# A change to a kernel

A Trainium2 kernel in raw Bass. Each change is traced through the code before it is run; then its result is given, and at the end why.

## The inputs

From the reference program:

~~~python
kernel_name = 'mk_recurrent_d1_jaxref_r4_5720d6'
~~~

The reference program's inputs, by name, type and shape:

~~~text
L0_attn_x: float32 [2, 2048, 256]
L0_attn_Ws: float32 [16, 256]
L0_attn_bs: float32 [16]
L0_attn_Wi: float32 [16, 256]
L0_attn_bi: float32 [16]
L0_attn_Wo: float32 [256, 16]
L0_attn_bo: float32 [256]
L0_attn_Wg: float32 [256, 256]
L0_attn_bg: float32 [256]
L0_attn_ln_w: float32 [256]
L0_attn_ln_b: float32 [256]
L0_attn_A: float32 [16, 16]
L0_ffn_input_ids: int32 [2, 128]
L0_ffn_gate_w: float32 [16, 256]
L0_ffn_gate_b: float32 [16]
L0_ffn_w13: float32 [16, 256, 256]
L0_ffn_w2: float32 [16, 256, 128]
L0_ffn_w13_s: float32 [256, 256]
L0_ffn_w2_s: float32 [256, 128]
~~~

## The kernel

This version passes the check below. Parts that the changes do not touch are left out, as marked.

~~~python
import concourse.bass as bass
from concourse import mybir
from contextlib import ExitStack
import numpy as np
class Counter:
    def __init__(self, handle, unit=1):
        self.handle, self.unit, self.value = handle, unit, 0
    def give(self):
        self.value += self.unit
        return self, self.value
class Queue:
    def __init__(self, counter):
        self.steps, self.counter = [], counter
    def do(self, make, *marks, counter=None, quiet=False):
        mark = None if quiet else (counter or self.counter).give()
        self.steps.append((make, marks, mark))
        return mark
    def emit(self, engine):
        reached = {}
        for make, marks, mark in self.steps:
# ... lines 21 to 27 left out
def recurrent_gated_moe(nc: bass.Bass, x, w13t, w2t, router_wt, router_b, gate_wt, gate_b_row, state_wt, input_wt,
                        state_b, input_b, rec_at, out_wt, out_b_row, ln_w, ln_b, out, x_parts_dram, y_dram, ys_dram):
# ... lines 30 to 32 left out
    P = 128
    T, D = x.shape
    KD = D // P
    NT = T // P
    E = router_wt.shape[2]
    N = rec_at.shape[0]
    F = w2t.shape[0]
    TOPK = 4
    ROUTE_SCALE = 2.5
    EPS = 1e-5
    BT = 4
    NB = NT // BT
    BW = BT * P
    G = P // N
    L = 16
    C = BW // L
    SEQS = 2
    XS, WS = 16.0, 64.0
    DESCALE = 1.0 / (XS * WS)
    NBLK = T * TOPK // P + E
    NPAIR = NBLK // 2
    WG, W2 = KD * 2 * F, D
    WE = 2 * WG + 2 * W2
    STAGES = 4
    SPLIT3 = ((0, 0), (0, 1), (1, 0))
    ctx = ExitStack()
    with ctx:
        def sb(name, shape, dt=f32):
            return ctx.enter_context(nc.sbuf_tensor(name, shape, dt))
        def sem(name, unit=1):
            return Counter(ctx.enter_context(nc.semaphore(name)), unit)
# ... lines 64 to 66 left out
        w_shared = sb("w_shared", [P, WE], f16)
        w_stage = sb("w_stage", [P, STAGES, WG + W2])
        xT = sb("xT", [P, 2, KD, T], f16)
        xn_f = sb("xn_f", [P, BT, D])
        xn_parts = sb("xn_parts", [P, 2, BT, 2, D], f16)
        zn_f = sb("zn_f", [P, BT, D])
        zn_parts = sb("zn_parts", [P, BT, 2, D], f16)
        zT = sb("zT", [P, 2, KD, BW], f16)
# ... lines 75 to 87 left out
        lnw_sb = sb("lnw_sb", [P, KD])
        lnb_sb = sb("lnb_sb", [P, KD])
        router_f = sb("router_f", [P, KD, E])
        router_p = sb("router_p", [P, 2, KD, E], f16)
        router_bias = sb("router_bias", [P, E])
        gate_p = sb("gate_p", [P, 2, KD, D], f16)
        state_pad = sb("state_pad", [P, 2, KD, 2 * P - N], f16)
# ... lines 95 to 99 left out
        H = [sb(f"H{i}", [P, C, L]) for i in range(2)]
# ... lines 101 to 110 left out
        h_parts = sb("h_parts", [P, 2, 2, 2, F], f16)
# ... lines 112 to 126 left out
        chosen_before = scratch_of((NB + 1) * E // 2, "p (b e) -> p b e", dt=f16, e=E)
# ... lines 128 to 159 left out
        def stage_of(width, pattern=None, **dims):
            v = stages[:, used[0]:used[0] + width]
            used[0] += width
            assert used[0] <= STAGES * (WG + W2)
            return v.rearrange(pattern, **dims) if pattern else v
        gate_f = stage_of(KD * D, "p (k d) -> p k d", k=KD)
        state_f = stage_of(2 * KD * N, "p (i k n) -> p i k n", i=2, k=KD)
        state_rep = stage_of(KD * G * N, "p (k g n) -> p k g n", k=KD, g=G)
        state_sum = stage_of(KD * N, "p (k n) -> p k n", k=KD)
        state_w = stage_of(KD * N, "p (k n) -> p k n", k=KD)
# ... lines 170 to 172 left out
        sh_silu = xn_parts[:, 0, 0:2, :, :].rearrange("p b i d -> p (b i d)").bitcast(f32)
        sh_h = xn_parts[:, 0, 2:4, :, :].rearrange("p b i d -> p (b i d)").bitcast(f32)
        sh_parts = xn_parts[:, 1, 0:2, :, :].rearrange("p b i d -> p b (i d)")
        sh_y = xn_f[:, :, :].rearrange("p (s b) d -> p s b d", s=2)
# ... lines 177 to 182 left out
        XG_RING, YS_RING = 6, 4
        xT_flat = xT[:, :, :, :].rearrange("p i k t -> p (i k t)")
# ... lines 185 to 190 left out
        FIN_RING = 8
        fin_ring = w_all[:, :, :].rearrange("p e w -> p (e w)")[:, 0:FIN_RING * 2 * (TOPK + 1) * D].bitcast(f32)\
            .rearrange("p (r k d) -> p r k d", r=FIN_RING, k=TOPK + 1)
        bank = [ctx.enter_context(nc.psum_tensor(f"bank{i}", [P, 512], f32)) for i in range(8)]
        s_pe, s_act, s_dve, s_pool = sem("pe_done"), sem("act_done"), sem("dve_done"), sem("pool_done")
        pe, act, dve, pool, sync = Queue(s_pe), Queue(s_act), Queue(s_dve), Queue(s_pool), Queue(None)
        def load(dst, src, name, *marks, queue=None):
            return (queue or sync).do(lambda e: e.dma_start(dst, src), *marks, counter=sem(name, 16))
# ... lines 199 to 221 left out
        for j, cmp in enumerate((ALU.is_ge, ALU.is_gt)):
# ... lines 223 to 236 left out
        s_bd = sem("rec_in", 16)
        for g in range(G):
            rec_in = sync.do(lambda e, g=g: e.dma_start(rec_bd[g * N:(g + 1) * N, g * N:(g + 1) * N], rec_at), z[3],
                             counter=s_bd)
        r_hi = dve.do(lambda e: e.tensor_scalar(router_p[:, 0, :, :], router_f[:, :, :], WS, None, ALU.mult), router_in)
        r_lo = dve.do(lambda e: e.scalar_tensor_tensor(out=router_p[:, 1, :, :], in0=router_f[:, :, :], scalar=WS,
                                                       in1=router_p[:, 0, :, :], op0=ALU.mult, op1=ALU.subtract), r_hi)
        stage_free, w_ready, staged = [()] * STAGES, {}, {}
        s_w13 = [sem(f"w13_in{i}", 16) for i in range(STAGES)]
        s_w2 = [sem(f"w2_in{i}", 16) for i in range(STAGES)]
        ORDER_E = (E, *range(E))
        def load_weights(n):
            e_idx, i = ORDER_E[n], n % STAGES
            staged[n] = (
                sync.do(lambda q: q.dma_start(stage[i][:, 0:WG], w13t[:, e_idx, :]), *stage_free[i], counter=s_w13[i]),
                sync.do(lambda q: q.dma_start(stage[i][:, WG:WG + W2], w2t[:, e_idx, :]), *stage_free[i], counter=s_w2[i]))
        def split_weights(n):
            e_idx, st = ORDER_E[n], stage[n % STAGES]
            dst = w_shared[:, :] if e_idx == E else w_all[:, e_idx, :]
            marks = []
            for hi, lo, src in ((dst[:, 0:WG], dst[:, WG:2 * WG], st[:, 0:WG]),
                                (dst[:, 2 * WG:2 * WG + W2], dst[:, 2 * WG + W2:WE], st[:, WG:WG + W2])):
                w = act.do(lambda q, src=src: q.activation(src, src, ACT.Copy, scale=WS), *staged[n])
                h = act.do(lambda q, hi=hi, src=src: q.activation(hi, src, ACT.Copy), w)
                marks.append(pool.do(lambda q, hi=hi, lo=lo, src=src: q.tensor_tensor(lo, src, hi, ALU.subtract), h))
            stage_free[n % STAGES], w_ready[e_idx] = (marks[1],), (h, marks[1])
            if n + STAGES <= E:
# ... lines 264 to 270 stand in the diff
            for n in range(q * SB, (q + 1) * SB):
                st = dve.do(lambda e, n=n: e.bn_stats(stats[:, n, :], x_sb[:, n, :]), x_in[n // XL])
            for n in range(q * SB, (q + 1) * SB):
                mv = dve.do(lambda e, n=n: e.bn_aggr(mean_var[:, n, :], stats[:, n, :]), st)
            v = mean_var[:, r, 1]
            a = dve.do(lambda e: e.tensor_scalar(var2[:, 0, r], v, 1.0, EPS, ALU.mult, ALU.add), mv)
            b = dve.do(lambda e: e.tensor_scalar(var2[:, 1, r], v, 1.0 + EPS, EPS * EPS, ALU.mult, ALU.add), mv)
            stats_of[q] = act.do(lambda e: e.activation(root2[:, :, r], var2[:, :, r], ACT.Sqrt), a, b)
        def norm_scale(q):
            r = slice(q * SB, (q + 1) * SB)
            y = dve.do(lambda e: e.reciprocal(rstd2[:, :, r], root2[:, :, r]), stats_of[q])
            y = dve.do(lambda e: e.tensor_tensor(newton[:, :, r], rstd2[:, :, r], rstd2[:, :, r], ALU.mult), y)
            y = dve.do(lambda e: e.tensor_tensor(newton[:, :, r], newton[:, :, r], var2[:, :, r], ALU.mult), y)
            y = dve.do(lambda e: e.tensor_scalar(newton[:, :, r], newton[:, :, r], -0.5 * XS, 1.5 * XS, ALU.mult, ALU.add), y)
            rstd_ready.append(dve.do(lambda e: e.tensor_tensor(rstd2[:, :, r], rstd2[:, :, r], newton[:, :, r], ALU.mult), y))
        TP = [bank[0], bank[1]]
        tp = {"n": 0, "free": [(), ()]}
        def transposed(src_of, dst, ready, engine, *extra):
            s = tp["n"] % 2
            tb = TP[s][:, :].bitcast(f16)
            for j in range(2 * BT):
                t = pe.do(lambda e, j=j: e.transpose(tb[:, j * P:(j + 1) * P], src_of(j), ident_h[:, :]),
                          idh, *ready, *tp["free"][s], quiet=j < 2 * BT - 1)
            view = tb.rearrange("p (k t) -> p k t", k=KD) if len(dst.shape) == 3 else tb
            copy = (lambda e: e.activation(dst, view, ACT.Copy)) if engine is act else (lambda e: e.tensor_copy(dst, view))
            ev = engine.do(copy, t, *extra)
            tp["free"][s], tp["n"] = (ev,), tp["n"] + 1
            return t, ev
        ROUTE = [bank[2], bank[7]]
        parts_free, xf_free, xT_ready, xp_out, xn_made = [(), ()], [(), ()], {}, [], {}
        s_xp = [sem(f"x_parts_out{i}", 16) for i in range(2)]
        xp_view = x_parts_dram.rearrange("(n p) (i d) -> p n i d", p=P, i=2)
        def x_norm(b):
            ready, s = rstd_ready[b * BT // SB], b % 2
            xf = (xn_f, zn_f)[s]
            for i in range(BT):
                nx = dve.do(lambda e, n=b * BT + i, i=i: e.tensor_scalar(xf[:, i, :], x_sb[:, n, :], mean_var[:, n, 0:1],
                                                                         rstd2[:, 0, n:n + 1], ALU.subtract, ALU.mult),
                            ready, *xf_free[s])
            xh = act.do(lambda e: e.activation(xn_parts[:, s, :, 0, :], xf[:, :, :], ACT.Copy), nx, *parts_free[s])
            xl = pool.do(lambda e: e.tensor_tensor(xn_parts[:, s, :, 1, :], xf[:, :, :], xn_parts[:, s, :, 0, :],
                                                   ALU.subtract), xh, *parts_free[s])
            xf_free[s], xn_made[b] = (xl,), (xh, xl)
            xp_out.append(sync.do(lambda e: e.dma_start(xp_view[:, b * BT:(b + 1) * BT, :, :], xn_parts[:, s, :, :, :]), xl,
                                  counter=s_xp[s]))
        def x_transpose(b):
            s, made = b % 2, []
            for part in range(2):
                t, ev = transposed(lambda j, part=part: xn_parts[:, s, j % BT, part, (j // BT) * P:(j // BT + 1) * P],
                                   xT[:, part, :, b * BW:(b + 1) * BW], (xn_made[b][part],), dve if part else act)
                made.append(ev)
            parts_free[s] = (t, xp_out[b])
            xT_ready[b] = tuple(made)
        R, RANK = {"scored": {}}, bank[3]
        def route_batch(b):
            cols = slice(b * BT * E, (b + 1) * BT * E)
            order = [(pa, pw, k) for k in range(KD) for pa in range(2) for pw in range(2)]
            for n in range(b * BT, (b + 1) * BT):
                for j, (pa, pw, k) in enumerate(order):
                    rt = pe.do(lambda e, n=n, j=j, pa=pa, pw=pw, k=k:
                               e.matmul(ROUTE[b % 2][:, n * E:(n + 1) * E], xT[:, pa, k, n * P:(n + 1) * P],
                                        router_p[:, pw, k, :], start=j == 0, stop=j == len(order) - 1),
                               *xT_ready[b], r_lo, *R["scored"].get(b - 2, ()), quiet=j < len(order) - 1)
            R["sc"] = act.do(lambda e: e.activation(scores[:, :, :].rearrange("p n e -> p (n e)")[:, cols], ROUTE[b % 2][:, cols],
                                                    ACT.Sigmoid, scale=DESCALE), rt)
# ... lines 336 to 349 left out
                iota_e[:, None, :].to_broadcast([P, BT * TOPK, E]), ALU.is_equal), m, iotas[1])
            def add(out_, a, c, *marks):
                return dve.do(lambda e: e.tensor_tensor(out_, a, c, ALU.add), *marks)
            m = add(chosen_2[:, :, :, :], chosen[:, r, 0:2, :], chosen[:, r, 2:4, :], m)
            any_ = add(chosen_any[:, r, :], chosen_2[:, :, 0, :], chosen_2[:, :, 1, :], m)
            m = add(chosen_2[:, 0:2, 0, :], chosen_any[:, first:first + 2, :], chosen_any[:, first + 2:first + 4, :], any_)
            m = add(chosen_batch if b else chosen_before[:, 1, :], chosen_2[:, 0, 0, :], chosen_2[:, 1, 0, :], m)
            if b:
                m = add(chosen_before[:, b + 1, :], chosen_before[:, b, :], chosen_batch, m)
            R["before", b + 1], R["any", b] = m, any_
        def rank_batch(b):
            first = b * BT
            out_of = RANK[:, first * E:(first + BT) * E]
            pe.do(lambda e: e.matmul(out_of, before_h[:, :], chosen_any[:, first:first + BT, :].rearrange("p n e -> p (n e)"),
                                     start=True, stop=False), R["any", b], before_ready, quiet=True)
            if b:
                pe.do(lambda e: e.matmul(out_of.rearrange("p (t e) -> p t e", e=E), ones_h[:, :],
                                         chosen_before[:, b:b + 1, :].to_broadcast([P, BT, E]), start=False, stop=False),
                      R["before", b], ones_ready[2], quiet=True)
            for i in range(BT - 1):
                R["rank"] = pe.do(lambda e, i=i: e.matmul(
# ... lines 371 to 384 stand in the diff
                route_batch(b - 2)
            if b < NB:
                split_weights(b)
            if 0 <= b - 4 < NB:
# ... lines 389 to 436 stand in the diff
                      R["before", NB])
            m = dve.do(lambda e: e.tensor_scalar(count_i[0:E, 0:1], SMALL[0:E, 0:1], float(P - 1), None, ALU.add), c)
            m = dve.do(lambda e: e.tensor_scalar(count_i[0:E, 1:2], count_i[0:E, 0:1], 7, None,
                                                 ALU.arith_shift_right), m)
            m = dve.do(lambda e: e.tensor_copy(nblk_f[0:E, :], count_i[0:E, 1:2]), m)
            nb = dve.do(lambda e: e.tensor_copy(nblk_h[0:E, :], nblk_f[0:E, 0:1].to_broadcast([E, P])), m)
            pe.do(lambda e: e.matmul(SMALL[:, 32:32 + E], nblk_h[0:E, :], tri_h[:, 1, :], start=True, stop=True), nb,
                  tri_ready, quiet=True)
            be = pe.do(lambda e: e.matmul(SMALL[0:E, 64:65], tri_h[:, 0, :], nblk_h[0:E, 0:1], start=True, stop=True))
            bs = dve.do(lambda e: e.tensor_copy(blk_start[:, :], SMALL[:, 32:32 + E]), be)
            be = dve.do(lambda e: e.tensor_copy(blk_end[0:E, :], SMALL[0:E, 64:65]), be)
            R["slot_e"] = dve.do(lambda e: e.scalar_tensor_tensor(
                out=slot_e[:, :, :], in0=blk_start[:, None, :].to_broadcast([P, NT, E]), scalar=float(P),
                in1=RANK[:, :].rearrange("p (n e) -> p n e", e=E), op0=ALU.mult, op1=ALU.add), bs, R["rank"])
            d = dve.do(lambda e: e.tensor_scalar(ended[0:E, :], iota_blk[0:E, :], blk_end[0:E, 0:1], None, ALU.is_ge), be)
            R["eb"] = pe.do(lambda e: e.matmul(SMALL[0:1, 128:128 + NBLK], ones_col[0:E, :], ended[0:E, :], start=True,
                                               stop=True), d, ones_ready[0])
        def pick(dst, src, ready):
            m = dve.do(lambda e: e.tensor_tensor(picked[:, :, :, :], chosen[:, :, :, :],
                                                 src[:, :, None, :].to_broadcast([P, NT, TOPK, E]), ALU.mult), ready)
# ... lines 457 to 466 left out
        def table_tile(n):
# ... lines 468 to 470 left out
            hi = dve.do(lambda e: e.tensor_tensor(hi_hot[:, r, :, :], iota_4[:, :, :], each(slot_hi, NBLK), ALU.is_equal),
                        R["slots"], iotas[0], *hot_free[r])
            lo = dve.do(lambda e: e.tensor_tensor(lo_hot[:, r, :, :], iota_4[:, 0:P, :], each(slot_lo, P), ALU.is_equal),
                        R["slots"], *hot_free[r])
            lo = dve.do(lambda e: e.tensor_tensor(lo_hot[:, r, :, :], lo_hot[:, r, :, :], each(entry_h, P), ALU.mult), lo,
                        entry_ready)
            for k in range(TOPK):
                m = pe.do(lambda e, k=k: e.matmul(TABLE[:, 0:NBLK], lo_hot[:, r, :, k], hi_hot[:, r, :, k],
                                                  start=n == 0 and k == 0, stop=n == NT - 1 and k == TOPK - 1),
                          hi, lo, quiet=k < TOPK - 1)
            hot_free[r] = (m,)
            R["table"] = m
        def finish_table():
            m = dve.do(lambda e: e.tensor_copy(rows_f[:, :], TABLE[:, 0:NBLK]), R["table"])
            a = dve.do(lambda e: e.scalar_tensor_tensor(out=empty[:, :], in0=rows_f[:, :], scalar=0.0, in1=pad_row[:, :],
                                                        op0=ALU.is_equal, op1=ALU.mult), m, iotas[3])
# ... lines 487 to 496 left out
        def pick_weights(i):
            q = NT // 4
            r = slice(i * q, (i + 1) * q)
            m = dve.do(lambda e: e.tensor_tensor(picked[:, r, :, :], chosen[:, r, :, :],
                                                 scores[:, r, None, :].to_broadcast([P, q, TOPK, E]), ALU.mult), R["table"])
# ... lines 502 to 504 left out
        def route_weights():
# ... lines 506 to 508 left out
            m = dve.do(lambda e: e.tensor_tensor(topk_w[:, :, :], topk_w[:, :, :],
                                                 norm[:, :, None].to_broadcast([P, NT, TOPK]), ALU.mult), m)
            R["weights"] = dve.do(lambda e: e.tensor_scalar(topk_w[:, :, :], topk_w[:, :, :], ROUTE_SCALE / WS, None,
                                                            ALU.mult), m)
        MID = P - N
        def load_small():
            free = tuple(m for marks in stage_free for m in marks)
            gate_in = load(gate_f, gate_wt, "gate_in", *free)
            state_in = load(state_f[:, 0, :, :], state_wt, "state_in", *free)
            input_in = load(state_f[:, 1, :, :], input_wt, "input_in", *free)
            gb_in = load(bias_in[:, 0, :], gate_b_row, "gb_in", *free)
            ob_in = load(bias_in[:, 1, :], out_b_row, "ob_in", *free)
            R["small"] = (gate_in, state_in, input_in, gb_in, ob_in)
        def state_weights():
# ... lines 523 to 525 left out
            srep = dve.do(lambda e: e.tensor_copy(state_rep[:, :, :, :],
                                                  state_sum[:, :, None, :].to_broadcast([P, KD, G, N])), ssum)
            for k in range(KD):
                sw = dve.do(lambda e, k=k: e.tensor_scalar(state_w[:, k, :], state_sum[:, k, :], lnw_sb[:, k:k + 1], WS,
                                                           ALU.mult, ALU.mult), ssum, lnw_in)
            hi = dve.do(lambda e: e.tensor_copy(state_pad[:, 0, :, MID:P], state_w[:, :, :]), sw, z[4])
            R["state_w"] = dve.do(lambda e: e.tensor_tensor(state_pad[:, 1, :, MID:P], state_w[:, :, :],
                                                            state_pad[:, 0, :, MID:P], ALU.subtract), hi)
            for k in range(KD):
                mm = pe.do(lambda e, k=k: e.matmul(SMALL[:, 0:1], state_rep[:, k, :, :].rearrange("p g n -> p (g n)"),
                                                   lnb_sb[:, k:k + 1], start=k == 0, stop=k == KD - 1), srep, lnb_in, R["experts"])
# ... lines 537 to 539 left out
        def bias_weights():
            gate_in, _, _, gb_in, ob_in = R["small"]
            for k in range(KD):
                mm = pe.do(lambda e, k=k: e.matmul(TABLE[0:1, 0:D], lnb_sb[:, k:k + 1], gate_f[:, k, :], start=k == 0,
                                                   stop=k == KD - 1), gate_in, lnb_in, R["tokens"], R["rows"])
            b0 = dve.do(lambda e: e.tensor_tensor(bias_f[:, 0, :], bias_in[:, 0, :], TABLE[0:1, 0:D], ALU.add), gb_in, mm)
            R["bias_0"] = b0
            b1 = dve.do(lambda e: e.tensor_scalar(bias_f[:, 0, :], bias_f[:, 0, :], 1.0 / DESCALE, None, ALU.mult), b0)
            last = dve.do(lambda e: e.tensor_scalar(bias_f[:, 1, :], bias_in[:, 1, :], 1.0 / DESCALE, None, ALU.mult),
                          ob_in)
            s_br = sem("bias_rows_in", 16)
            for j in range(3):
                part = dve.do(lambda e, j=j: e.tensor_copy(bias_part[:, j, :, :], bias_f[:, :, :]), b1, last)
                if j < 2:
                    last = dve.do(lambda e, j=j: e.tensor_tensor(bias_f[:, :, :], bias_f[:, :, :], bias_part[:, j, :, :],
                                                                 ALU.subtract), part)
                R["bias_rows"] = sync.do(lambda e, j=j: e.dma_start(bias_rows[j:j + 1, :, :], bias_part[:, j, :, :]), part,
                                         counter=s_br)
            R["gate_bias_product"] = mm
        def gate_weights():
            mm = R["gate_bias_product"]
            for k in range(KD):
                gw = dve.do(lambda e, k=k: e.tensor_scalar(gate_f[:, k, :], gate_f[:, k, :], lnw_sb[:, k:k + 1], WS,
                                                           ALU.mult, ALU.mult), mm, lnw_in)
            hi = dve.do(lambda e: e.tensor_copy(gate_p[:, 0, :, :], gate_f[:, :, :]), gw)
            R["gate_w"] = dve.do(lambda e: e.tensor_tensor(gate_p[:, 1, :, :], gate_f[:, :, :], gate_p[:, 0, :, :],
                                                           ALU.subtract), hi)
        U, GATE = bank[6], bank[7]
        Z = {"f": xf_free[1], "parts": (), "T": (), "gate": ()}
        gate_ready = {}
        def z_norm(b):
            ready = rstd_ready[b * BT // SB]
            for i in range(BT):
                Z["zn"] = dve.do(lambda e, n=b * BT + i, i=i: e.tensor_scalar(
                    zn_f[:, i, :], x_sb[:, n, :], mean_var[:, n, 0:1], rstd2[:, 1, n:n + 1], ALU.subtract, ALU.mult),
                    ready, *Z["f"])
        def z_hi(b):
            Z["hi"] = act.do(lambda e: e.activation(zn_parts[:, :, 0, :], zn_f[:, :, :], ACT.Copy), Z["zn"], *Z["parts"])
        def z_lo(b):
            lo = dve.do(lambda e: e.tensor_tensor(zn_parts[:, :, 1, :], zn_f[:, :, :], zn_parts[:, :, 0, :],
                                                  ALU.subtract), Z["hi"], *Z["parts"])
            Z["f"], Z["made"] = (lo,), (Z["hi"], lo)
        def z_transpose(b, part):
            t, ev = transposed(lambda j: zn_parts[:, j % BT, part, (j // BT) * P:(j // BT + 1) * P], zT[:, part, :, :],
                               (Z["made"][part],), act if part == 0 else dve, *Z["T"])
            Z["parts"] = (t,)
            Z.setdefault("ev", []).append(ev)
        def z_input(b):
            ready, Z["ev"] = tuple(Z["ev"][-2:]), []
            Z["ready"] = ready
            steps = [(k, pz, pw) for k in range(KD) for pz, pw in SPLIT3]
            for j, (k, pz, pw) in enumerate(steps):
                R["u"] = pe.do(lambda e, j=j, k=k, pz=pz, pw=pw:
                               e.matmul(U[:, :], state_pad[:, pw, k, MID - b * N:MID - b * N + P], zT[:, pz, k, :],
                                        start=b == 0 and j == 0, stop=b == NB - 1 and j == len(steps) - 1),
                               *ready, R["state_w"], R["state_bias"], quiet=j < len(steps) - 1)
        def z_gate(b, half):
            for i2 in range(2):
                i = half * 2 + i2
                steps = [(k, pz, pw) for k in range(KD) for pz, pw in SPLIT3]
                for j, (k, pz, pw) in enumerate(steps):
                    pe.do(lambda e, i=i, i2=i2, j=j, k=k, pz=pz, pw=pw:
                          e.matmul(GATE[:, i2 * D:(i2 + 1) * D], zT[:, pz, k, i * P:(i + 1) * P], gate_p[:, pw, k, :],
                                   start=j == 0, stop=False), R["gate_w"], R["bias_0"], *Z["ready"], *Z["gate"],
                          quiet=True)
                gm = pe.do(lambda e, i2=i2: e.matmul(GATE[:, i2 * D:(i2 + 1) * D], ones_row3[:, :], bias_rows[:, 0, :],
                                                     start=False, stop=True), R["bias_rows"], ones_ready[1])
            n = b * BT + half * 2
            gs = act.do(lambda e: e.activation(mix_sb[:, n:n + 2, :].rearrange("p n d -> p (n d)"), GATE[:, :],
                                               ACT.Tanh, scale=0.5 * DESCALE), gm, R["weights"])
            Z["gate"], Z["T"] = (gs,), (gm,)
            gate_ready[n] = gate_ready[n + 1] = gs
        def u_done():
            R["u_sb"] = act.do(lambda e: e.activation(u_sb[:, :, :].rearrange("p c j -> p (c j)"), U[:, :], ACT.Identity,
                                                      bias=state_bias[:, 0:1], scale=DESCALE), R["u"], R["state_bias"])
        SP = [bank[6], bank[7]]
        scan = {"tanh": None, "n": 0, "start": None, "free": None}
        def scan_step(p, j):
            if scan["free"] is None:
                scan["free"] = [(R["u_sb"],), Z["gate"]]
            n = scan["n"]
            sp, first = SP[n % 2], p == 0 and j == 0
            a = pe.do(lambda e: e.matmul(sp[:, 0:C], ident_f[:, :], u_sb[:, :, j], start=True, stop=first), idf,
                      R["u_sb"], *scan["free"][n % 2])
# ... lines 624 to 628 left out
            scan["tanh"], scan["n"], scan["free"][n % 2] = t, n + 1, (t,)
        def scan_shift(p):
            n = scan["n"]
            sp = SP[n % 2]
            m = pe.do(lambda e: e.matmul(sp[:, 0:1], shift_f[:, :], H[p][:, C - 1:C, L - 1], start=True, stop=True),
                      shift_ready, scan["tanh"], *scan["free"][n % 2])
            dve.do(lambda e: e.tensor_copy(start[p][:, 1:C], H[p][:, 0:C - 1, L - 1]), scan["tanh"])
            b = dve.do(lambda e: e.tensor_copy(start[p][:, 0:1], sp[:, 0:1]), m)
            scan["n"], scan["start"], scan["free"][n % 2] = n + 1, b, (b,)
        def scan_check():
# ... lines 639 to 642 left out
            m = pe.do(lambda e: e.matmul(sp[0:1, 0:1], differ_max[:, :], ones_col[:, :], start=True, stop=True), d,
                      ones_ready[0], *scan["free"][n % 2])
            R["flag"] = dve.do(lambda e: e.tensor_copy(flag[:, :], sp[0:1, 0:1]), m)
        GU, HT, YP = [bank[2], bank[3]], bank[4], bank[5]
        s_xg = [sem(f"x_gathered{i}", 16) for i in range(XG_RING)]
        s_ys = [sem(f"y_scattered{i}", 16) for i in range(YS_RING)]
        M = {"gathered": {}, "xg_read": {}, "xT": {}, "gu": {}, "gu_free": {}, "h": {}, "ht_free": (), "yp_free": (),
             "scattered": {}, "down": {}, "ys": {}, "hf": {}, "htc": {}, "hT": {}}
        expert_value = {}
        def gather(n):
            free = (M["xg_read"][n - XG_RING],) if n >= XG_RING else (shared["last"], *xp_out)
            for j in range(2):
                M["gathered"][n] = pool.do(lambda e, j=j: e.indirect_dma_start(
                    out=x_ring[:, n % XG_RING, j, :], out_offset=None, in_=x_parts_dram,
                    in_offset=bass.IndirectOffsetOnAxis(ap=token_of[:, 2 * n + j:2 * n + j + 1], axis=0)),
                    R["tokens"], *free, counter=s_xg[n % XG_RING])
        def scatter(n):
            for j in range(2):
                M["scattered"][n] = pool.do(lambda e, j=j: e.indirect_dma_start(
                    out=y_dram, out_offset=bass.IndirectOffsetOnAxis(ap=row_of[:, 2 * n + j:2 * n + j + 1], axis=0),
                    in_=y_ring[:, n % YS_RING, j, :], in_offset=None), R["rows"], M["ys"][n],
                    counter=s_ys[n % YS_RING])
        VL = 8
        def load_experts(b0):
            def make(e):
# ... lines 668 to 670 left out
                for i, v in enumerate(values):
                    expert_value[b0 + i] = v
                return loads[-1]
            pe.do(make, R["experts"], quiet=True)
        def pair_x(n):
            s = n % 2
            free = (M["gu"][n - 2],) if n >= 2 else (shared["last"],)
            t, M["xT"][n] = transposed(lambda j: x_ring[:, n % XG_RING, j // 4, (j % 4) * P:(j % 4 + 1) * P],
                                       xg_T[:, s, :], (M["gathered"][n],), dve, *free)
            M["xg_read"][n] = t
        def pair_up(n):
            gu = GU[n % 2]
            for j in range(2):
# ... lines 684 to 686 left out
                steps = [(k, px, pw) for k in range(KD) for px, pw in SPLIT3]
                for i, (k, px, pw) in enumerate(steps):
                    M["gu"][n] = pe.do(lambda e, b=b, j=j, i=i, k=k, px=px, pw=pw: e.matmul(
                        gu[:, j * 2 * F:(j + 1) * 2 * F],
                        xg_T[:, n % 2, ((j * 2 + px) * KD + k) * P:((j * 2 + px) * KD + k + 1) * P],
                        w_all[:, bass.ds(expert_value[b], 1), pw * WG + k * 2 * F:pw * WG + (k + 1) * 2 * F],
                        start=i == 0, stop=i == len(steps) - 1), M["xT"][n], *all_w,
                        *M["gu_free"].get(n - 2, gu_first), quiet=i < len(steps) - 1)
            gv = gu[:, :].rearrange("p (b f) -> p b f", b=2)
            sg = act.do(lambda e: e.activation(silu_sb[:, n % 2, :, :], gv[:, :, 0:F], ACT.Silu, scale=DESCALE),
                        M["gu"][n], *M["hf"].get(n - 2, ()))
            hf = dve.do(lambda e: e.scalar_tensor_tensor(out=h_sb[:, n % 2, :, :], in0=gv[:, :, F:2 * F], scalar=DESCALE,
                                                         in1=silu_sb[:, n % 2, :, :], op0=ALU.mult, op1=ALU.mult), sg,
                        *M["hf"].get(n - 2, ()))
            M["gu_free"][n] = (hf,)
        def pair_split(n):
            hf, = M["gu_free"][n]
            hh = act.do(lambda e: e.activation(h_parts[:, n % 2, :, 0, :], h_sb[:, n % 2, :, :], ACT.Copy), hf,
                        *M["htc"].get(n - 2, ()))
            hl = dve.do(lambda e: e.tensor_tensor(h_parts[:, n % 2, :, 1, :], h_sb[:, n % 2, :, :],
                                                  h_parts[:, n % 2, :, 0, :], ALU.subtract), hh)
            M["h"][n], M["hf"][n] = (hh, hl), (hl,)
        def pair_h(n):
            tb = HT[:, :].bitcast(f16)
            for q in range(4):
                t = pe.do(lambda e, q=q: e.transpose(tb[:, q * P:(q + 1) * P], h_parts[:, n % 2, q // 2, q % 2, :],
                                                     ident_h[:, :]), *M["h"][n], *M["ht_free"], quiet=q < 3)
            M["htc"][n] = (t,)
            c = dve.do(lambda e: e.tensor_copy(hT_sb[:, n % 2, :, :, :].rearrange("p b i f -> p (b i f)"), tb[:, 0:4 * P]),
                       t, *((M["down"][n - 2],) if n >= 2 else ()))
            M["ht_free"], M["hT"][n] = (c,), c
        def pair_down(n):
            for j in range(2):
                for i, (ph, pw) in enumerate(SPLIT3):
                    m = pe.do(lambda e, b=2 * n + j, j=j, i=i, ph=ph, pw=pw: e.matmul(
                        YP[:, j * D:(j + 1) * D], hT_sb[:, n % 2, j, ph, :],
                        w_all[:, bass.ds(expert_value[b], 1), 2 * WG + pw * W2:2 * WG + (pw + 1) * W2],
                        start=i == 0, stop=i == 2), M["hT"][n], *M["yp_free"], quiet=not (i == 2 and j == 1))
            M["down"][n] = m
            r = n % YS_RING
            free = (M["scattered"][n - YS_RING],) if n >= YS_RING else ()
            y = act.do(lambda e: e.activation(y_ring[:, r, :, :].rearrange("p b d -> p (b d)"), YP[:, :], ACT.Copy),
                       m, *free)
            M["yp_free"], M["ys"][n] = (y,), y
# ... lines 731 to 769 left out
        def general_recurrence():
            for q, steps in ((pe, fallback_pe), (act, fallback_act), (dve, fallback_dve)):
                q.do(steps, quiet=True)
        O = {"free": [(), ()]}
        Hv = [H_p[:, i, :, :].rearrange("p c j -> p (c j)") for i in range(2)]
        def out_weights():
            outw_in = sync.do(lambda e: e.dma_start(zn_f[:, 1, :], out_wt), *Z["f"], counter=sem("outw_in", 16))
            zero = pool.do(lambda e: e.memset(outw_p[:, :, :, :], 0.0), shared["last"])
            hi = dve.do(lambda e: e.tensor_scalar(outw_c[:, 0, :], zn_f[:, 1, :], WS, None, ALU.mult), outw_in)
            lo = dve.do(lambda e: e.scalar_tensor_tensor(out=outw_c[:, 1, :], in0=zn_f[:, 1, :], scalar=WS,
                                                         in1=outw_c[:, 0, :], op0=ALU.mult, op1=ALU.subtract), hi)
            s_ow = sem("outw_placed", 16)
            for g in range(G):
                O["w"] = sync.do(lambda e, g=g: e.dma_start(outw_p[g * N:(g + 1) * N, :, g, :],
                                                            outw_c[g * N:(g + 1) * N, :, :]), lo, zero, counter=s_ow)
        def state_parts():
            hh = act.do(lambda e: e.activation(H_p[:, 0, :, :], H[1][:, :, :], ACT.Copy, scale=XS), R["flag"])
            O["h"] = (hh, dve.do(lambda e: e.scalar_tensor_tensor(out=H_p[:, 1, :, :], in0=H[1][:, :, :], scalar=XS,
                                                                  in1=H_p[:, 0, :, :], op0=ALU.mult, op1=ALU.subtract), hh))
        def out_mix(n):
            ob, g, i = SP[n % 2], n // BT, n % BT
            for j, (ph, pw) in enumerate(SPLIT3):
                pe.do(lambda e, j=j, ph=ph, pw=pw, ob=ob, g=g, i=i:
                      e.matmul(ob[:, 0:D], Hv[ph][:, i * P:(i + 1) * P], outw_p[:, pw, g, :], start=j == 0, stop=False),
                      *O["h"], O["w"], *O["free"][n % 2], quiet=True)
            om = pe.do(lambda e, ob=ob: e.matmul(ob[:, 0:D], ones_row3[:, :], bias_rows[:, 1, :], start=False, stop=True),
                       R["bias_rows"])
            q = dve.do(lambda e: e.tensor_scalar(xn_f[:, n % BT, :], x_sb[:, n, :], mean_var[:, n, 0:1],
                                                 rstd2[:, 0, n:n + 1], ALU.subtract, ALU.mult),
                       *shared["y_free"][0], *shared["y_free"][1], *O.get(("q", n - BT), ()))
            a = dve.do(lambda e: e.scalar_tensor_tensor(out=mix_sb[:, n, :], in0=mix_sb[:, n, :], scalar=1.0,
                                                        in1=ob[:, 0:D], op0=ALU.add, op1=ALU.mult), om, gate_ready[n])
            O["free"][n % 2] = (a,)
            O["mix", n] = dve.do(lambda e: e.scalar_tensor_tensor(
                out=mix_sb[:, n, :], in0=mix_sb[:, n, :], scalar=0.5 * DESCALE * XS, in1=xn_f[:, n % BT, :], op0=ALU.mult,
# ... lines 805 to 828 stand in the diff
        for b in range(NB):
            side += [(1.2, z_norm, b), (0.5, z_hi, b), (1.0, z_lo, b), (1.0, z_transpose, b, 0), (1.0, z_transpose, b, 1),
                     (2.6, z_input, b), (2.8, z_gate, b, 0), (2.8, z_gate, b, 1)]
        side += [(0.5, u_done)]
        for p in range(2):
            side += [(1.0, scan_step, p, j) for j in range(L)] + [(0.5, scan_shift, p)]
        side += [(0.5, out_weights), (0.5, scan_check), (2.0, general_recurrence), (1.0, state_parts)]
        side += [(1.4, out_mix, n) for n in range(NT)]
        whole, spent = sum(step[0] for step in side), 0.0
        def beside(share):
            nonlocal spent
            while side and spent < share * whole:
                cost, step, *args = side.pop(0)
                step(*args)
                spent += cost
        AHEAD = XG_RING - 2
        for n in range(AHEAD):
            gather(n)
        pair_x(0)
        pair_x(1)
        pair_up(0)
# ... lines 850 to 867 left out
        all_scattered = [M["scattered"][n] for n in range(NPAIR - YS_RING, NPAIR)]
        s_yin = [sem(f"y_in{i}", 16) for i in range(FIN_RING)]
        y_view = y_dram[0:T * TOPK, :].rearrange("(n p k) d -> p n k d", p=P, k=TOPK)
        s_out = [sem(f"out_stored{i}", 16) for i in range(FIN_RING)]
        o_view = out.rearrange("(n p) d -> p n d", p=P)
        last_pe = M["down"][NPAIR - 1]
        stored, y_in, finished = {}, {}, []
        def load_results(n):
            r = n % FIN_RING
            free = (stored[n - FIN_RING],) if n >= FIN_RING else (last_pe,)
            sync.do(lambda e: e.dma_start(fin_ring[:, r, TOPK, :], ysh_view[:, n, :]),
                    *shared["y_free"][0], *shared["y_free"][1], *free, counter=s_yin[r])
            y_in[n] = sync.do(lambda e: e.dma_start(fin_ring[:, r, 0:TOPK, :], y_view[:, n, :, :]), *all_scattered,
                              counter=s_yin[r])
        def result(n):
            r = n % FIN_RING
            acc, c = fin_ring[:, r, TOPK, :], y_in[n]
            for k in range(TOPK):
                c = dve.do(lambda e, k=k: e.scalar_tensor_tensor(
                    out=acc, in0=fin_ring[:, r, k, :], scalar=topk_w[:, n, k:k + 1], in1=acc, op0=ALU.mult, op1=ALU.add),
                    c, R["weights"])
            sg = act.do(lambda e: e.activation(acc, acc, ACT.Silu), c)
            m = pool.do(lambda e: e.tensor_tensor(acc, acc, mix_sb[:, n, :], ALU.mult), sg, O["mix", n])
            finished.append((n, acc, m))
        def store(n, acc, m):
            m = dve.do(lambda e: e.scalar_tensor_tensor(out=acc, in0=acc, scalar=1.0 / XS, in1=x_sb[:, n, :], op0=ALU.mult,
                                                        op1=ALU.add), m)
            stored[n] = act.do(lambda e: e.dma_start(o_view[:, n, :], acc), m, counter=s_out[n % FIN_RING])
# ... lines 896 to 906 left out
        for n in range(NT - FIN_RING, NT):
            sync.do(lambda e: e.nop(), stored[n], quiet=True)
# ... lines 909 to 924 left out
def kernel(**inputs):
# ... lines 926 to 928 left out
    P = 128
    B, S, D = a["L0_attn_x"].shape
# ... lines 931 to 965 left out
~~~

## The check

Each version is built for the chip and then run in the instruction-level simulator with its race detector on. The run must end, and the outputs must be finite and agree with the reference within bounds. A version can fail by a data race, a semaphore race, a deadlock, NaN or inf, wrong values, a read of memory that it has not written, or a refusal by the build. The simulator fills memory that was never written with NaN and refuses most reads of bytes that still belong to an earlier tile.

## Change 1, to the kernel above

~~~diff
--- before.py
+++ after.py
@@ -264,7 +264,7 @@
                 load_weights(n + STAGES)
         for n in range(STAGES):
             load_weights(n)
-        SB = NT // 2
+        SB = NT // 4
         rstd_ready, stats_of = [], {}
         def norm_stats(q):
             r = slice(q * SB, (q + 1) * SB)
@@ -371,14 +371,60 @@
                     RANK[:, (first + i + 1) * E:(first + BT) * E].rearrange("p (t e) -> p t e", e=E), ones_h[:, :],
                     chosen_any[:, first + i:first + i + 1, :].to_broadcast([P, BT - 1 - i, E]), start=False,
                     stop=i == BT - 2), ones_ready[2], quiet=i < BT - 2)
+        SG, SU, SY = bank[4], bank[5], [bank[0], bank[1]]
+        shared = {"free": [(), ()], "up_free": (), "parts_read": (), "y_free": [(), ()], "out": []}
+        s_sy = [sem(f"shared_y_out{i}", 16) for i in range(2)]
+        ysh_view = ys_dram.rearrange("(n p) d -> p n d", p=P)
+        def shared_up(b):
+            for half, bk in ((0, SG), (1, SU)):
+                steps = [(k, px, pw) for k in range(KD) for px, pw in SPLIT3]
+                for j, (k, px, pw) in enumerate(steps):
+                    m = pe.do(lambda e, half=half, bk=bk, j=j, k=k, px=px, pw=pw:
+                              e.matmul(bk[:, :], w_shared[:, pw * WG + (2 * k + half) * F:pw * WG + (2 * k + half + 1) * F],
+                                       xT[:, px, k, b * BW:(b + 1) * BW], start=j == 0, stop=j == len(steps) - 1),
+                              *w_ready[E], *xT_ready[b], *shared["up_free"], quiet=j < len(steps) - 1)
+                if half == 0:
+                    sg = act.do(lambda e: e.activation(sh_silu, SG[:, :], ACT.Silu, scale=DESCALE), m, *shared["up_free"], *xp_out[-2:])
+            shared["up"] = (m, sg)
+        def shared_hidden(b):
+            m, sg = shared["up"]
+            hf = dve.do(lambda e: e.scalar_tensor_tensor(out=sh_h, in0=SU[:, :], scalar=DESCALE, in1=sh_silu,
+                                                         op0=ALU.mult, op1=ALU.mult), m, sg)
+            shared["up_free"] = (hf,)
+            hh = act.do(lambda e: e.activation(sh_parts[:, 0, :], sh_h, ACT.Copy), hf, *shared["parts_read"])
+            shared["h"] = (hh, pool.do(lambda e: e.tensor_tensor(sh_parts[:, 1, :], sh_h, sh_parts[:, 0, :], ALU.subtract),
+                                       hh))
+        def shared_down(b):
+            for half, bk in enumerate(SY):
+                for i2 in range(2):
+                    i = half * 2 + i2
+                    for j, (ph, pw) in enumerate(SPLIT3):
+                        m = pe.do(lambda e, i=i, i2=i2, j=j, ph=ph, pw=pw, bk=bk:
+                                  e.matmul(bk[:, i2 * D:(i2 + 1) * D], sh_parts[:, ph, i * P:(i + 1) * P],
+                                           w_shared[:, 2 * WG + pw * W2:2 * WG + (pw + 1) * W2], start=j == 0,
+                                           stop=j == 2), *shared["h"], *tp["free"][0], *tp["free"][1],
+                                  *shared["free"][half], quiet=not (i2 == 1 and j == 2))
+                ev = act.do(lambda e, half=half, bk=bk: e.activation(sh_y[:, half, :, :],
+                                                                     bk[:, :].rearrange("p (b d) -> p b d", b=2),
+                                                                     ACT.Copy, scale=1.0 / WS), m,
+                            *shared["y_free"][half], *xf_free[0])
+                o = sync.do(lambda e, half=half: e.dma_start(ysh_view[:, b * BT + half * 2:b * BT + half * 2 + 2, :],
+                                                             sh_y[:, half, :, :]), ev, counter=s_sy[half])
+                shared["y_free"][half] = (o,)
+                shared["free"][half] = (ev,)
+            shared["last"], shared["parts_read"] = m, (m,)
         norm_stats(0)
         norm_stats(1)
         norm_scale(0)
         for b in range(NB + 4):
+            if b >= NB + 2:
+                shared_up(b - NB - 2)
             if b < NB:
                 x_norm(b)
-            if b == 0:
-                norm_scale(1)
+            if b < 2:
+                norm_stats(b + 2)
+            if b < 3:
+                norm_scale(b + 1)
             if 0 <= b - 1 < NB:
                 x_transpose(b - 1)
             if 0 <= b - 2 < NB:
@@ -389,48 +435,10 @@
                 choose_batch(b - 4)
             if 0 <= b - 5:
                 rank_batch(b - 5)
+            if b >= NB + 2:
+                shared_hidden(b - NB - 2)
+                shared_down(b - NB - 2)
         rank_batch(NB - 1)
-        SG, SU = bank[4], bank[5]
-        shared = {"free": (), "y_free": [(), ()], "out": []}
-        s_sy = [sem(f"shared_y_out{i}", 16) for i in range(2)]
-        ysh_view = ys_dram.rearrange("(n p) d -> p n d", p=P)
-        def shared_up(b):
-            for half, bk in ((0, SG), (1, SU)):
-                steps = [(k, px, pw) for k in range(KD) for px, pw in SPLIT3]
-                for j, (k, px, pw) in enumerate(steps):
-                    m = pe.do(lambda e, half=half, bk=bk, j=j, k=k, px=px, pw=pw:
-                              e.matmul(bk[:, :], w_shared[:, pw * WG + (2 * k + half) * F:pw * WG + (2 * k + half + 1) * F],
-                                       xT[:, px, k, b * BW:(b + 1) * BW], start=j == 0, stop=j == len(steps) - 1),
-                              *w_ready[E], *xT_ready[b], *shared["free"], quiet=j < len(steps) - 1)
-                if half == 0:
-                    sg = act.do(lambda e: e.activation(sh_silu, SG[:, :], ACT.Silu, scale=DESCALE), m, *xp_out[-2:])
-            shared["up"] = (m, sg)
-        def shared_hidden(b):
-            m, sg = shared["up"]
-            hf = dve.do(lambda e: e.scalar_tensor_tensor(out=sh_h, in0=SU[:, :], scalar=DESCALE, in1=sh_silu,
-                                                         op0=ALU.mult, op1=ALU.mult), m, sg)
-            hh = act.do(lambda e: e.activation(sh_parts[:, 0, :], sh_h, ACT.Copy), hf)
-            shared["h"] = (hh, pool.do(lambda e: e.tensor_tensor(sh_parts[:, 1, :], sh_h, sh_parts[:, 0, :], ALU.subtract),
-                                       hh))
-        def shared_down(b):
-            frees = []
-            for half, bk in ((0, SG), (1, SU)):
-                for i2 in range(2):
-                    i = half * 2 + i2
-                    for j, (ph, pw) in enumerate(SPLIT3):
-                        m = pe.do(lambda e, i=i, i2=i2, j=j, ph=ph, pw=pw, bk=bk:
-                                  e.matmul(bk[:, i2 * D:(i2 + 1) * D], sh_parts[:, ph, i * P:(i + 1) * P],
-                                           w_shared[:, 2 * WG + pw * W2:2 * WG + (pw + 1) * W2], start=j == 0,
-                                           stop=j == 2), *shared["h"], quiet=not (i2 == 1 and j == 2))
-                ev = act.do(lambda e, half=half, bk=bk: e.activation(sh_y[:, half, :, :],
-                                                                     bk[:, :].rearrange("p (b d) -> p b d", b=2),
-                                                                     ACT.Copy, scale=1.0 / WS), m,
-                            *shared["y_free"][half], *xf_free[0])
-                o = sync.do(lambda e, half=half: e.dma_start(ysh_view[:, b * BT + half * 2:b * BT + half * 2 + 2, :],
-                                                             sh_y[:, half, :, :]), ev, counter=s_sy[half])
-                shared["y_free"][half] = (o,)
-                frees.append(ev)
-            shared["free"], shared["last"] = tuple(frees), m
         SMALL, TABLE = bank[6], bank[7]
         def route_blocks():
             c = pe.do(lambda e: e.matmul(SMALL[0:E, 0:1], chosen_before[:, NB, :], ones_h[:, 0:1], start=True, stop=True),
@@ -805,24 +813,24 @@
                 op1=ALU.add), a, q)
             O["q", n] = (O["mix", n],)
         route_blocks()
-        shared_up(0)
         route_slots()
-        shared_hidden(0)
+        ahead = NB + 4 - (NB + 2)
         for n in range(NT):
             table_tile(n)
-            if n % 4 == 0:
-                shared_down(n // 4)
-            b = 1 + n // 4
-            if n % 4 == 1 and b < NB:
+            b = ahead + n // 5
+            if n % 5 == 0 and b < NB:
                 shared_up(b)
-            if n % 4 == 3 and b < NB:
+            if n % 5 == 3 and b < NB:
                 shared_hidden(b)
+            if n % 5 == 1 and ahead < b <= NB:
+                shared_down(b - 1)
             if n % 3 == 0 and NB + n // 3 <= E:
                 split_weights(NB + n // 3)
         finish_table()
         all_w = w_ready[E - 1]
         gu_first = (R["sc"], R["slot_e"])
-        M["yp_free"], M["ht_free"] = shared["free"], shared["free"]
+        M["yp_free"], M["ht_free"] = shared["up_free"], shared["up_free"]
+        tp["free"] = list(shared["free"])
         load_small()
         side = [(1.5, pick_weights, i) for i in range(4)] + [(1.5, route_weights)]
         side += [(2.5, state_weights), (5.0, bias_weights), (1.5, gate_weights)]
~~~

### Trace

1. The hunks in order.
 - `SB = NT // 4`: width of the statistics slices and the index into `rstd_ready`.
 - The shared expert moves up. `SY = [bank[0], bank[1]]` takes the down products. New keys are `up_free`, `parts_read` and a per-half `free`. `hh` gains `parts_read`; `sg` gains `up_free`.
 - The main loop adds `norm_stats(b + 2)`, `norm_scale(b + 1)`, and up/hidden/down for `b >= NB + 2`.
 - The old shared block is removed.
 - The table loop takes period 5, with up at 0, down of the previous batch at 1, and hidden at 3. `yp_free`, `ht_free` and `tp["free"]` get new values.

2. Sizes. A transpose set has `2 * BT` = 8 blocks indexed by `j // BT` under KD, so KD=2 and D=256. `RANK[:, :]` splits 512 columns into NT x E. `SMALL[:, 32:32 + E]` next to column 64 fits E=16, which gives NT=32, NB=8. `bk[:, :]` as a [P,512] product gives F=128. Hence SB=8.

3. Statistics. Before the loop come stats 0 and 1 and scale 0. Trip 0 does stats 2 and scale 1; trip 1, stats 3 and scale 2; trip 2, scale 3. `x_norm(b)` reads `rstd_ready[b // 2]`, appended in trip b // 2 - 1 (or before the loop for b < 2). Is any scale traced before its stats? Scale 3 in trip 2 uses `stats_of[3]` from trip 1. `rstd_ready` is appended in the order 0,1,2,3, so the later `z_norm` index is right too. Closed.

4. The up banks. `SG`, `SU` are banks 4 and 5. In the printed loop, transposes use 0/1, routing 2/7 and ranking 3. `up_free` is `hf`, which reads `SU` and waits on `sg`, the reader of `SG`. The next up's matmuls wait on it. Closed.

5. First use of the `xn_parts` aliases. `shared_up(0)` comes in trip 10, while `x_transpose(7)` was in trip 8. `sg` waits on `m`, a later matmul, and the Trainium skill's TensorE page states that matmuls complete in program order, so the transposes have finished reading. `*xp_out[-2:]` covers the stores of batches 6 and 7, each of which waits for its `xl`. Closed for `sh_silu`; `sh_h` and `sh_parts` follow through `hf` and `hh`.

6. Down products in banks 0 and 1. The matmuls wait on `tp["free"][0]` and `[1]`, the last evacuations of the transposes, and on `shared["free"][half]`, the previous `ev` of that bank. Afterwards `tp["free"] = list(shared["free"])`. `tp["n"]` is 16, so the next transpose uses bank 0 and waits on the half-0 `ev`. Right bank, closed.
 - `HT` and `YP` (banks 4, 5) start behind the last `up_free`, which is `hf(7)`. Closed.

7. `sh_y` over `xn_f`: `ev` waits on `y_free[half]` and `xf_free[0]`. Each `s_sy[half]` store waits on an `ev` that waited for the previous store, so the increments are ordered. Closed.

8. Schedule by hand, `ahead` = 2.
 - Trip 10: up(0), hidden(0), down(0). Trip 11: up(1), hidden(1), down(1).
 - n=0: up(2). n=1: b=2, `ahead < b` false. n=3: hidden(2).
 - n=5: up(3). n=6: down(2). n=8: hidden(3).
 - n=10: up(4). n=11: down(3). n=13: hidden(4). So on, until up(7) at n=25, down(6) at n=26 and hidden(7) at n=28. n=30: b=8, no up. n=31: down(7), as `b <= NB`.
 All eight batches run once, in order. `shared["up"]` is overwritten at n=5, after hidden(2) took it at n=3. `shared["h"]` of batch 2 lives until n=6. Values are consistent. PE never waits on something traced behind it: no cycle here.

9. Reuse of each buffer now that up(3) precedes down(2).
 - `sh_silu`: `sg(3)` waits on `hf(2)`, its reader. Closed.
 - `sh_parts[:, 0]`: `hh(3)` waits on `parts_read`, down(2)'s last matmul. The pool write of part 1 waits on `hh(3)`. Closed.
 - `sh_h`: written by `hf`, read by `hh` (ACT) and by the pool `tensor_tensor(sh_parts[:, 1, :], sh_h, ...)`. What orders `hf(3)` behind both reads of batch 2?

10. `hf(3)` waits only on `m, sg`. `hh(2)` is ahead of `sg(3)` on the strict-FIFO ACT queue; closed for ACT. For the pool read, `m` is the last matmul of up(3). Consumers of that pool mark on PE are the down(2) matmuls via `*shared["h"]`, and they are traced at n=6, after up(3) at n=5. So `m` says nothing about the pool read.
 For batch 1 it did: down(0) precedes up(1) in PE order, and likewise down(1) precedes up(2). The link is lost for batches 3 to 7, each against the batch before it.

11. Could another path supply the order?
 - DVE between n=3 and n=8 waits in `table_tile` on `R["slots"]`, constants and `hot_free[r]`. At n=8 a two-slot ring waits on `table_tile(6)`'s matmul, traced before down(2) in the same trip. A larger ring waits on something older. The lines defining `r` are left out; only one slot would close it, and an indexed `r` indicates at least two.
 - ACT ahead of `sg(3)`: `split_weights(9)` at n=3 waits on `staged[9]`, whose load was released by the pool mark of split 5. That is older than the batch-2 pool read.
 - PE ahead of up(3)'s end: `w_ready[E]`, `xT_ready[3]`, `hf(2)` and table products. `hf(2)` comes before the pool read, not after it.
 - Sync: `load_weights(13)` waits on a pool mark after that read, but nothing on DVE, or on what DVE waits for, waits for load 13 by n=8.
 No printed wait puts the pool read of `sh_h` for batch 2 before the DVE write for batch 3.

12. Correction of scope for step 9: `parts_read` guards `hh`, not `hf`, so it cannot cover `sh_h`. The overlap is real memory, `xn_parts[:, 0, 2:4]`, the full [P,512] fp32 view on both sides. Pool and DVE are independent engines, so this is a read against an unordered write.

13. Remaining places. `gather` waits on `shared["last"]`, down(7)'s last matmul, behind every PE reader of `xT` and behind `shared["h"]`. `out_weights` uses the same mark. The final results wait on both `y_free` entries, now the batch-7 stores. Closed.

14. Ranking. The only fault found is the missing order between the pool subtract of hidden(2) and `hf(3)` on `sh_h`, and likewise for each later batch against the batch before it. In simulated time the pool read probably finishes long before, so values would likely be right, but a detector that follows semaphore order should report it. The forecast is a data race; the remaining doubt is the unseen hot ring and the detector's reach.

Verdict before the run: it fails with a data race (chance of passing: 14 in 100).

### Result

The version failed with a data race.

~~~text
RaceCondition: Single-core race (core 0)
WRITE(xn_parts) without proper synchronization with prior op READ(xn_parts) which is Pool instruction #55, but this WRITE is only synchronized with Pool instructions through #52.
Prior Instruction I-12786 :  PL TensorTensor wait:S[act_done]>=74 out=[dt.float16@xn_parts_set+2560:[[4096, 128], [1, 512]]] in=[dt.float32@xn_parts_set+512:[[2048, 128], [1, 512]], dt.float16@xn_parts_set+2048:[[4096, 128], [1, 512]]] op=AluOpType.subtract  update:S[pool_done]++1
Current Instruction I-11274 : DVE TensorScalarPtr wait:S[act_done]>=79 out=[dt.float32@xn_parts_set+512:[[2048, 128], [1, 512]]] in=[dt.float32@bank5_set:[[512, 128], [1, 512]], 0.0009765625, dt.float32@xn_parts_set:[[2048, 128], [1, 512]]] op0=AluOpType.mult reverse0=False op1=AluOpType.mult reverse1=False apply_transpose=False is_tensor_scalar_addr=False is_scalar_tensor_tensor=True is_tensor_tensor_scan=False negate_second_output=False  update:S[dve_done]++1
~~~

## Trying a fix

Step 10 of the trace found it. Pool #55, behind `act_done` 74, is batch 2's subtract in `shared_hidden`; the DVE write, behind `act_done` 79, is batch 3's `hf` on `sh_h`. The inherited order ends at Pool #52. `hf` must wait for the previous `shared["h"]`.

~~~diff
--- before.py
+++ after.py
@@ -390,5 +390,5 @@
             m, sg = shared["up"]
             hf = dve.do(lambda e: e.scalar_tensor_tensor(out=sh_h, in0=SU[:, :], scalar=DESCALE, in1=sh_silu,
-                                                         op0=ALU.mult, op1=ALU.mult), m, sg)
+                                                         op0=ALU.mult, op1=ALU.mult), m, sg, *shared.get("h", ()))
             shared["up_free"] = (hf,)
             hh = act.do(lambda e: e.activation(sh_parts[:, 0, :], sh_h, ACT.Copy), hf, *shared["parts_read"])
~~~

When `hf` is traced, `shared["h"]` still holds the previous batch's two readers of `sh_h`, so both are waited for directly; batch 0 gets an empty tuple. Those readers depend only on earlier work, so no cycle arises. No memory or semaphore is added. The other printed aliases already have their waits. What remains is a second race in the moved schedule that this report hid, perhaps through a left-out alias, so a pass is likely but not certain. Chance of passing: 86 in 100.

The patched version passed the check.

The run confirms that the added wait clears the reported race and that no second fault shows in the simulator; the patched version was not run on a chip. The patch cures the fault: `hf` waits for the previous batch's two readers of `sh_h`. The mark of `hh` adds no order, since `sg` already follows it on ACT. Only an overlap that was unsafe is given up, and the moved schedule stays. The printed code shows no other place to mend.

## Why change 1 failed

The rule comes from the message: a write must be synchronised with a prior read of the same bytes. Before the change, `shared_down(b)`, whose matmuls wait on `*shared["h"]`, was traced ahead of `shared_up(b + 1)`, so `m` carried the Pool completion to `hf`. The Trainium skill's architecture page has engines run in parallel, ordered by semaphores; a late Pool read on a chip would mix batch 3 into batch 2's low part.

The trace in hindsight. The forecast was right. Step 10 decided it, and its pair, batch 3 against batch 2, agrees with the counts in the message. Step 12 holds as well. Step 2 inferred E and F from layouts, and the message's row of 2048 floats supports its D=256. Step 11 rested on the left-out definition of `r` and guessed at least two slots; the failing run settles that the `hot_free` waits do not supply the order. Step 14's doubt about the detector's reach is settled too, and the patched version passed with the direct wait in place.

To carry over. When software pipelining moves the next batch's producer ahead of this batch's consumer, check for each single-buffered scratch whether its overwrite is still ordered, by a direct wait or by any chain of waits and queue order, behind the reads of every engine that reads it.
